# A change to a kernel

A Trainium2 kernel in raw Bass. Each change is traced through the code before it is run; then its result is given, and at the end why.

## The inputs

From the reference program:

~~~python
kernel_name = 'mk_adaln_attn_ffn_d2_seqx_r8_344e35'
~~~

The reference program's inputs, by name, type and shape:

~~~text
x: float32 [8, 128, 128]
cond_1024: float32 [8, 128]
L0_cond_router_W: float32 [256, 8]
L0_cond_router_bias: float32 [8]
L0_cond_w1: float32 [128, 256]
L0_cond_w3: float32 [128, 256]
L0_cond_w2: float32 [256, 128]
L0_cond_W1e: float32 [8, 128, 128]
L0_cond_W2e: float32 [8, 128, 128]
L0_attn_Win_f: float32 [512, 128]
L0_attn_convw_f: float32 [256, 4]
L0_attn_convb_f: float32 [256]
L0_attn_Wx_f: float32 [72, 256]
L0_attn_Wdt_f: float32 [256, 8]
L0_attn_bdt_f: float32 [256]
L0_attn_Alog_f: float32 [256, 32]
L0_attn_Dp_f: float32 [256]
L0_attn_Wout_f: float32 [128, 256]
L0_attn_ln_g_f: float32 [128]
L0_attn_ln_b_f: float32 [128]
L0_attn_Win_b: float32 [512, 128]
L0_attn_convw_b: float32 [256, 4]
L0_attn_convb_b: float32 [256]
L0_attn_Wx_b: float32 [72, 256]
L0_attn_Wdt_b: float32 [256, 8]
L0_attn_bdt_b: float32 [256]
L0_attn_Alog_b: float32 [256, 32]
L0_attn_Dp_b: float32 [256]
L0_attn_Wout_b: float32 [128, 256]
L0_attn_ln_g_b: float32 [128]
L0_attn_ln_b_b: float32 [128]
L0_attn_Wfuse: float32 [128, 256]
L0_attn_bfuse: float32 [128]
L0_cond2_Wx: float32 [128, 128]
L0_cond2_Wh: float32 [128, 128]
L0_cond2_b: float32 [128]
L0_ffn_weight: float32 [128, 128]
L1_cond_Wx: float32 [128, 512]
L1_cond_Wh: float32 [128, 512]
L1_cond_b: float32 [512]
L1_attn_Wr: float32 [128, 128]
L1_attn_Wk: float32 [128, 128]
L1_attn_Wv: float32 [128, 128]
L1_attn_Wo: float32 [128, 128]
L1_attn_decay: float32 [128]
L1_attn_ln_w: float32 [128]
L1_cond2_W1: float32 [128, 128]
L1_cond2_b1: float32 [128]
L1_cond2_W2: float32 [128, 128]
L1_cond2_b2: float32 [128]
L1_ffn_Wr: float32 [128, 8]
L1_ffn_router_bias: float32 [8]
L1_ffn_Wg: float32 [4, 128, 64]
L1_ffn_Wu: float32 [4, 128, 64]
L1_ffn_Wd: float32 [4, 64, 128]
L1_ffn_conv_w: float32 [4, 1, 128]
L1_ffn_conv_b: float32 [128]
~~~

## The kernel

This version passes the check below. Parts that the changes do not touch are left out, as marked.

~~~python
from contextlib import ExitStack
import concourse.bass as bass
from concourse import mybir
F32 = mybir.dt.float32
BF16 = mybir.dt.bfloat16
F16 = mybir.dt.float16
U32 = mybir.dt.uint32
ALU = mybir.AluOpType
ACT = mybir.ActivationFunctionType
AX_X = mybir.AxisListType.X
B, T, D = 8, 128, 128
N = B * T
HALF = N // 2
HB = B // 2
DI, NS, DC, DR = 256, 32, 4, 8
HS, E = 256, 8
G4 = 4
# ... lines 18 to 27 stand in the diff
    for name, width in parts:
        place[name] = (at, at + width)
        at += width
    return place, at
MAMBA = [("WinuT", DI), ("WinzT", DI), ("taps", DC * DI), ("WxBD", 2 * BD), ("WxC", 2 * 3 * NS), ("WdtP", DI),
         ("WoutT", 2 * D), ("Alog", 2 * NS), ("convb", 2), ("bdt", 2), ("Dp", 2), ("ln_g", 1), ("ln_b", 1)]
PACK0, W0 = columns([("xT", N), ("condT", B), ("RWx", E), ("RWt", E), ("rbias", E), ("w1", HS), ("w3", HS),
                     ("w2", HS), ("W1e", E * 128), ("W2e", E * 128)])
PACK1, W1 = columns([(f"{n}_{d}", w) for d in "fb" for n, w in MAMBA]
# ... lines 37 to 44 left out
def build(nc, pack0, pack1, conf, conb, out):
    ctx = ExitStack()
    with ctx:
        scopes = [ctx]
        def sb(name, shape, dt=F32):
            return scopes[-1].enter_context(nc.sbuf_tensor(name, shape, dt))
        def sem(name):
            return ctx.enter_context(nc.semaphore(name))
        p0 = sb("p0", [128, W0])
        p1 = sb("p1", [128, W1])
        cf = sb("cf", [128, WF])
        cb = sb("cb", [128, WB], BF16)
        PS = ctx.enter_context(nc.psum_tensor("PS", [128, 8, 512], F32))
        def w(name):
            for src, place in ((p0, PACK0), (p1, PACK1), (cf, CONF), (cb, CONB)):
                if name in place:
                    a, b = place[name]
                    return src[:, a:b]
            raise KeyError(name)
        xT = w("xT")
        condT = w("condT")
        ident = w("ident")
        meanw = w("mean")
# ... lines 68 to 75 left out
        g1 = sb("g1", [128, B])
        WxLs = sb("WxLs", [128, 4 * D])
        WhLs = sb("WhLs", [128, 4 * D])
        bLs = sb("bLs", [128, D])
        Wh3 = sb("Wh3", [128, 3, 4 * D], BF16)
        wrest = sb("wrest", [128, 4 * D])
# ... lines 82 to 88 stand in the diff
        WfG = sb("WfG", [128, 2, D])
        bF = sb("bF", [128, 1])
        class Router:
            def __init__(self, name, guarded):
                self.guarded = guarded
                self.s = sb(name + "_s", [128, 8, E])
                self.sel = sb(name + "_sel", [128, 8, E])
# ... lines 96 to 108 left out
                self.logits = sem(name + "_logits")
                self.scored = sem(name + "_scored")
                self.step = sem(name + "_step")
                self.turned = sem(name + "_turned")
                self.gates = sem(name + "_gates")
            def act(self, eng, bank):
                eng.wait_ge(self.logits, 1)
                eng.activation(self.s[:, :, :], PS[:, bank, 0:8 * E].rearrange("p (t e) -> p t e", e=E),
                               ACT.Sigmoid).then_inc(self.scored, 1)
            def dve(self, eng, bias, bank):
                done = [0]
                def after(ins):
                    done[0] += 1
                    ins.then_inc(self.step, 1)
                    eng.wait_ge(self.step, done[0])
# ... lines 124 to 126 left out
                for t in range(8):
                    done[0] += 1
                    eng.max(self.top[:, t, :], self.sel[:, t, :]).then_inc(self.step, 1)
                eng.wait_ge(self.step, done[0])
                for t in range(8):
                    done[0] += 1
                    eng.max_index(self.idx[:, t, :], self.top[:, t, :], self.sel[:, t, :]).then_inc(self.step, 1)
# ... lines 134 to 161 left out
            def pe_turn(self, eng, bank):
                n = 1 + 8 + 8 + 7 + (5 if self.guarded else 0) + 1 + 4
                eng.wait_ge(self.step, n)
                turned = PS[0:3 * E, bank, :].bitcast(BF16)
                for t in range(8):
                    mm = eng.transpose(turned[:, t * 128:(t + 1) * 128], self.parts[:, t, :], w("identb"))
                mm.then_inc(self.turned, 1)
# ... lines 169 to 175 left out
        pads = sem("pads")
# ... lines 177 to 185 left out
        eps = sb("eps", [128, 3])
# ... lines 187 to 201 left out
        sq = sb("sq", [128, HALF])
        sd = sb("sd", [128, HALF])
# ... lines 204 to 210 left out
        def seqs(ap):
            return ap.rearrange("p (b t) -> p b t", t=T)
# ... lines 213 to 215 left out
        def pos(eng, s, v):
            if v > 0:
                eng.wait_ge(s, v)
        def side_pe(eng, m, cb, cf):
            X = PS[:, 0 if cf == 0 else XB, :]
# ... lines 221 to 300 left out
        def side_act(eng, m, cb, cf):
            X = PS[:, 0 if cf == 0 else XB, :]
# ... lines 303 to 359 left out
        def side_dve(eng, m, cb, cf):
            X = PS[:, 0 if cf == 0 else XB, :]
# ... lines 362 to 393 left out
            if cb is not None:
                d, th = cb % 2, cb // 2
                if m == 28:
                    eng.wait_ge(k_rstd, 2 * cb + 2)
                    dst = seqs(lnout[d][:, :])
                    eng.tensor_tensor(dst[:, :, ::-1] if d else dst, seqs(cen[:, :]), seqs(sd[:, :]), ALU.mult)\
                       .then_inc(k_n, 1)
                elif m == 30 and d == 1:
                    eng.wait_ge(k_fuse, th + 1)
                    dst = x1[:, :].rearrange("p (t b) -> p b t", b=B)[:, th * HB:(th + 1) * HB, :]
                    eng.scalar_tensor_tensor(dst, seqs(X), bF[:, 0:1], seqs(xT[:, th * HALF:(th + 1) * HALF]),
                                             ALU.add, ALU.add).then_inc(k_x1, 1)
# ... lines 406 to 410 left out
        m_a, m_b, m_act, m_mul, m_acc, m_in, m_rev = (sem("moe_" + n)
# ... lines 412 to 423 left out
        with nc.Block() as block:
            @block.sync
            def _(eng):
                def load(dst, src, place, a, b, name):
                    lo, hi = place[a][0], place[b][1]
                    eng.dma_start(dst[:, lo:hi], src[:, lo:hi]).then_inc(loaded[name], 16)
                load(p0, pack0, PACK0, "xT", "rbias", "tokens")
                load(cb, conb, CONB, "identb", "less_lo", "routing")
                load(p0, pack0, PACK0, "w1", "w2", "shared")
                load(cf, conf, CONF, "iota8", "gate_rows", "consts")
                load(p0, pack0, PACK0, "W1e", "W2e", "experts")
                load(p1, pack1, PACK1, "WinuT_f", "fcb", "weights")
                load(cb, conb, CONB, "pick46", "pick32", "picks")
                for name in loads:
                    eng.wait_ge(loaded[name], 16)
# ... lines 439 to 451 stand in the diff
                    n += 1
                    ins.then_inc(prep_pool, 1)
                def after(ins):
                    did(ins)
                    eng.wait_ge(prep_pool, n)
# ... lines 457 to 468 left out
                for d, tag in enumerate("fb"):
                    did(eng.tensor_scalar(WfG[:, d, :], w("WfT")[:, d * 128:(d + 1) * 128], col("ln_g", d, 0), None,
                                          ALU.mult))
                    for h in range(2):
                        eng.wait_ge(prep_dve, 3)
                        did(eng.tensor_scalar(WoC[:, d, h, :], w("WoutT_" + tag)[:, h * 128:(h + 1) * 128], 0.5,
                                              mwo[:, d, h:h + 1], ALU.mult, ALU.add))
                for th in range(2):
                    if th:
                        L = 3 * D
                        did(eng.tensor_scalar(WxLs[:, 0:L], w("WxL")[:, 0:L], LIFT / 2, None, ALU.mult))
                        did(eng.tensor_scalar(WxLs[:, L:], w("WxL")[:, L:], LIFT, None, ALU.mult))
                        did(eng.tensor_scalar(WhLs[:, 0:L], w("WhL")[:, 0:L], 0.5, None, ALU.mult))
# ... lines 482 to 487 stand in the diff
                            if i < 2:
                                after(eng.tensor_tensor(wrest[:, :], left[:, :], Wh3[:, i, :], ALU.subtract))
                    eng.wait_ge(m_in, th + 1)
                    eng.tensor_copy(uin[1][:, th * HB:(th + 1) * HB, DC - 1:],
                                    uin[0][:, th * HB:(th + 1) * HB, :DC - 2:-1]).then_inc(m_rev, 1)
            POOL_FRONT = 2 * 7
            @block.tensor
            def _(eng):
                eng.wait_ge(loaded["tokens"], 16)
                for t in range(8):
                    eng.matmul(PS[:, 0, t * E:(t + 1) * E], xT[:, t * 128:(t + 1) * 128], w("RWx"),
                               start=(t == 0), stop=False, skip_group_check=True)
                    mm = eng.matmul(PS[:, 0, t * E:(t + 1) * E], condT[:, t:t + 1].to_broadcast([128, 128]),
                                    w("RWt"), start=False, stop=True, skip_group_check=True)
                mm.then_inc(r0.logits, 1)
                def accumulate(j):
# ... lines 504 to 506 left out
                    eng.matmul(PS[:, 6 + th, :], wt, mS[:, j % 2, :], start=(j == first[th]),
                               stop=(j == last[th]), skip_group_check=True).then_inc(m_acc, 1)
                def prepare():
# ... lines 510 to 513 left out
                    for i in range(2):
                        mm = eng.matmul(PS[:, 1, 16:17], w("WfT")[:, i * 128:(i + 1) * 128], col("ln_b", i, 0),
                                        start=(i == 0), stop=(i == 1), skip_group_check=True)
                    mm.then_inc(prep_pe, 1)
                    eng.wait_ge(prep_dve, 2)
                    eng.matmul(PS[:, 1, 24:25], w("ones"), asum[:, :], start=True, stop=True,
                               skip_group_check=True).then_inc(prep_pe, 1)
                    eng.wait_ge(prep_act, 7)
                    eng.matmul(PS[:, 1, 8:8 + B], w("C2T"), c2h[:, :], start=True, stop=True,
                               skip_group_check=True).then_inc(prep_pe, 1)
                eng.wait_ge(loaded["shared"], 16)
                for j, (th, kind, i) in enumerate(units):
                    cols = xT[:, th * HALF:(th + 1) * HALF]
# ... lines 527 to 531 left out
                    eng.matmul(PS[:, 2 + j % 2, :], wt, cols, start=True, stop=True).then_inc(m_a, 1)
                    if (kind, th, i) == ("expert", 0, 0):
                        eng.wait_ge(loaded["routing"], 16)
                        r0.pe_turn(eng, 1)
                        eng.wait_ge(r0.gates, 1)
# ... lines 537 to 554 left out
            def _(eng):
# ... lines 556 to 596 left out
                def did(ins):
                    nonlocal n
                    n += 1
                    ins.then_inc(prep_dve, 1)
                def after(ins):
                    did(ins)
                    eng.wait_ge(prep_dve, n)
# ... lines 604 to 678 left out
        with nc.Block() as block:
# ... lines 680 to 726 left out
            def _(eng):
                def copy_b(c, n, slot):
                    if locate(c, n) is None:
                        return
                    at_least(eng, s_b, c * NS, n + 1)
                    at_least(eng, s_dbu, c * 2 * NS, n * 2 - 2)
                    eng.activation(Bsb[:, slot, :], PS[:, BB, :], ACT.Copy).then_inc(s_bc, 1)
                def decay(c, n, h):
                    if locate(c, n) is None:
                        return
                    cc, nn = locate(c, n)
                    if isinstance(nn, int) and nn == 0:
                        eng.wait_ge(f_far, cc + 1)
                    at_least(eng, s_h, c * 2 * NS, n * 2 - 1 + h)
                    eng.activation(PS[:, AB[h], :], dt_[:, cc % 2, h, :], ACT.Exp,
                                   scale=Aneg[:, cc % 2, bass.ds(nn + h * NS, 1)]).then_inc(s_da, 1)
                def step(c, n, slot):
                    decay(c, n + 1, 0)
                    copy_b(c, n + 2, slot)
                    decay(c, n + 1, 1)
                    if isinstance(n, int):
                        side_act(eng, n, *neighbours(c))
                copy_b(0, 0, 0)
                decay(0, 0, 0)
                copy_b(0, 1, 1)
                decay(0, 0, 1)
                schedule(eng, step)
                for m in range(SLOTS):
                    side_act(eng, m, PASSES - 1, None)
            @block.gpsimd
            def _(eng):
                def step(c, n, slot):
                    if isinstance(n, int) and n == 0:
                        eng.wait_ge(f_dtu, c + 1)
                    at_least(eng, s_bc, c * NS, n + 1)
                    for h in range(2):
                        at_least(eng, s_h, c * 2 * NS, n * 2 - 3 + h)
                        eng.tensor_tensor(dBu[:, 2 * slot + h, :], dtu[:, c % 2, h, :], Bsb[:, slot, :], ALU.mult)\
                           .then_inc(s_dbu, 1)
                schedule(eng, step)
            @block.vector
            def _(eng):
# ... lines 769 to 774 left out
                def scan(c, n, slot, h):
# ... lines 776 to 778 left out
                    eng.tensor_tensor_scan(hst[:, 2 * slot + h, :], PS[:, AB[h], :], dBu[:, 2 * slot + h, :],
                                           0.0, ALU.mult, ALU.add).then_inc(s_h, 1)
                def gated(c):
# ... lines 782 to 804 left out
        x2 = sb("x2", [128, N])
        Hs = sb("Hs", [128, N])
        hp = sb("hp", [128, 2, 2, B], F16)
        gt = sb("gt", [128, 2, 5, B])
        vv = sb("vv", [128, 2, B])
        oo = sb("oo", [128, B])
        tc = sb("tc", [128, B])
        r_mm, r_h, r_ffn, r_x2 = (sem("rnn_" + n) for n in ("mm", "h", "ffn", "x2"))
        l_mm, l_g, l_v, l_c, l_o, l_t, l_h, l_hi, l_lo = (
# ... lines 814 to 819 stand in the diff
                def preload_rnn(c):
                    if c >= 2:
                        eng.wait_ge(r_h, (c - 1) * CH)
                    eng.matmul(PS[:, RB[c % 2], 0:CHB], w("WxR"), x1[:, c * CHB:(c + 1) * CHB], start=True,
                               stop=False, skip_group_check=True)
                def rnn_step(t):
# ... lines 826 to 828 left out
                    eng.matmul(PS[:, RB[c % 2], s * B:(s + 1) * B], w("WhR"),
                               hr[:, (t - 1) * B:t * B] if t else condT, start=False, stop=True,
                               skip_group_check=True).then_inc(r_mm, 1)
                def ternary(c):
                    eng.wait_ge(r_h, (c + 1) * CH)
                    if c:
                        eng.wait_ge(r_x2, c)
                    eng.matmul(PS[:, FB, 0:CHB], wq[:, :], hr[:, c * CHB:(c + 1) * CHB], start=True, stop=True)\
                       .then_inc(r_ffn, 1)
# ... lines 838 to 849 stand in the diff
                               stop=False, skip_group_check=True)
                def lstm_step(t):
                    c, s = divmod(t, CH)
                    def into(g):
                        return gates(c)[:, (s * G4 + g) * B:(s * G4 + g + 1) * B]
                    if t == 0:
                        for g in range(G4):
                            mm = eng.matmul(into(g), WhLs[:, g * 128:(g + 1) * 128], H0[:, :], start=False,
                                            stop=True, skip_group_check=True)
                    else:
                        for part, ready, weights in ((0, l_hi, (0, 1, 2)), (1, l_lo, (0, 1))):
                            eng.wait_ge(ready, t)
                            for i in weights:
                                for g in range(G4):
                                    mm = eng.matmul(into(g), Wh3[:, i, g * 128:(g + 1) * 128],
                                                    hp[:, (t - 1) % 2, part, :], start=False, stop=True,
                                                    skip_group_check=True)
                    mm.then_inc(l_mm, 1)
                preload_rnn(0)
                for c in range(NCH + LAG):
                    for s in range(CH):
                        if c >= LAG:
                            lstm_step((c - LAG) * CH + s)
                        if c < NCH:
                            rnn_step(c * CH + s)
# ... lines 875 to 885 stand in the diff
                    for s in range(CH):
                        if c >= LAG:
                            t = (c - LAG) * CH + s
                            eng.wait_ge(l_mm, t + 1)
                            if t >= 2:
                                eng.wait_ge(l_h, t - 1)
                            eng.activation(gt[:, t % 2, 0:G4, :],
                                           PS[:, LB[c % 2], s * G4 * B:(s + 1) * G4 * B]
                                           .rearrange("p (g b) -> p g b", b=B), ACT.Tanh, scale=1.0 / LIFT)\
                               .then_inc(l_g, 1)
                        if c < NCH:
                            t = c * CH + s
                            eng.wait_ge(r_mm, t + 1)
                            eng.activation(hr[:, t * B:(t + 1) * B], PS[:, RB[c % 2], s * B:(s + 1) * B], ACT.Tanh,
                                           bias=w("bR")).then_inc(r_h, 1)
                        if c >= LAG:
# ... lines 902 to 907 stand in the diff
                for c in range(NCH + LAG):
                    for s in range(CH):
                        if c >= LAG:
                            t = (c - LAG) * CH + s
                            cur, nxt = gt[:, t % 2, :, :], gt[:, (t + 1) % 2, :, :]
                            eng.wait_ge(l_g, t + 1)
                            eng.wait_ge(l_c, t + 1)
                            eng.scalar_tensor_tensor(vv[:, :, :], cur[:, 0:2, :], 1.0, cur[:, 3:5, :],
                                                     ALU.add, ALU.mult).then_inc(l_v, 1)
                            eng.wait_ge(l_v, t + 1)
                            eng.scalar_tensor_tensor(nxt[:, 4, :], vv[:, 1, :], 0.5, vv[:, 0, :],
                                                     ALU.mult, ALU.add).then_inc(l_c, 1)
# ... lines 920 to 924 left out
                            eng.tensor_tensor(Hs[:, t * B:(t + 1) * B], oo[:, :], tc[:, :], ALU.mult)\
                               .then_inc(l_h, 1)
                            eng.wait_ge(l_hi, t + 1)
                            eng.wait_ge(l_h, t + 1)
                            eng.tensor_tensor(hp[:, t % 2, 1, :], Hs[:, t * B:(t + 1) * B], hp[:, t % 2, 0, :],
                                              ALU.subtract).then_inc(l_lo, 1)
                        if s == 0 and 1 <= c <= NCH:
# ... lines 932 to 1102 stand in the diff
    import concourse.bacc as bacc
    from concourse.bass_utils import run_bass_kernel_spmd
    x = {k: np.asarray(v) for k, v in inputs.items()}
    def packed(place, width, parts):
        a = np.zeros((128, width), np.float32)
# ... lines 1108 to 1123 left out
    m1 = {}
# ... lines 1125 to 1158 left out
    pick8 = np.zeros((3 * E, E, 128), np.float32)
    for e in range(E):
        pick8[[e, E + e, 2 * E + e], e, :] = 1
    pickpair = np.concatenate([pick8[:, e, 0:64] for e in range(4)], axis=1)
# ... lines 1163 to 1175 left out
~~~

## The check

Each version is built for the chip and then run in the instruction-level simulator with its race detector on. The run must end, and the outputs must be finite and agree with the reference within bounds. A version can fail by a data race, a semaphore race, a deadlock, NaN or inf, wrong values, a read of memory that it has not written, or a refusal by the build. The simulator fills memory that was never written with NaN and refuses most reads of bytes that still belong to an earlier tile.

## Change 1, to the kernel above

~~~diff
--- before.py
+++ after.py
@@ -18,10 +18,13 @@
 CH = 8
 NCH = T // CH
 CHB = CH * B
+PT = 16
+PW, PIECES = PT * B, T // PT
 QUIET, TURNS = 11, 8
 BD = 3 * NS + DR
 SLOTS = 31
 LIFT = 2.0 ** 14
+LN2 = 0.6931471805599453
 FAR = 1.0e24
 def columns(parts):
     at, place = 0, {}
@@ -82,7 +85,8 @@
         H0 = sb("H0", [128, B])
         dscale = sb("dscale", [128, T])
         dinv = sb("dinv", [128, T])
-        keep = sb("keep", [128, N])
+        keep = sb("keep", [128, PW])
+        bias2 = sb("bias2", [128, E])
         cbh = sb("cbh", [128, 2, 2])
         mwo = sb("mwo", [128, 2, 2])
         WoC = sb("WoC", [128, 2, 2, D])
@@ -439,13 +443,13 @@
             @block.gpsimd
             def _(eng):
                 eng.memset(eps[:, 0:1], 1e-5).then_inc(pads, 1)
-                eng.memset(eps[:, 1:2], 1e-6).then_inc(pads, 1)
+                eng.memset(eps[:, 1:2], 63.5 * LN2).then_inc(pads, 1)
                 eng.memset(eps[:, 2:3], 1.0).then_inc(pads, 1)
                 for d in range(2):
                     eng.memset(uin[d][:, :, 0:DC - 1], 0.0).then_inc(pads, 1)
                 eng.memset(keep[:, :], 1.0).then_inc(pads, 1)
                 eng.wait_ge(pads, 6)
-                eng.memset(seqs(keep[:, :])[:, :, 0:1], 0.0).then_inc(pads, 1)
+                eng.memset(keep[:, :].rearrange("p (b t) -> p b t", t=PT)[:, :, 0:1], 0.0).then_inc(pads, 1)
                 n = 0
                 def did(ins):
                     nonlocal n
@@ -482,6 +486,9 @@
                         after(eng.tensor_copy(WhLs[:, L:], w("WhL")[:, L:]))
                         did(eng.tensor_scalar(bLs[0:G4, :], w("bL")[0:G4, :], w("gate_lift")[0:G4, :], None, ALU.mult))
                         did(eng.tensor_scalar(H0[:, :], condT, LIFT, None, ALU.mult))
+                        did(eng.tensor_scalar(w("WoT"), w("WoT"), w("ln_w"), None, ALU.mult))
+                        did(eng.tensor_scalar(w("Wd"), w("Wd"), 0.5, None, ALU.mult))
+                        did(eng.tensor_scalar(bias2[:, :], w("frb"), 2.0, None, ALU.mult))
                         for i in range(3):
                             left = WhLs if i == 0 else wrest
                             after(eng.tensor_copy(Wh3[:, i, :], left[:, :]))
@@ -814,6 +821,256 @@
             sem("lstm_" + n) for n in ("mm", "g", "v", "c", "o", "t", "h", "hi", "lo"))
         RB, LB, FB = (0, 1), (2, 3), 4
         LAG = 2
+        TAIL, AFTER = 34, 34
+        PAD = (DC - 1) * B
+        x3 = sb("x3", [128, N])
+        vp = sb("vp", [128, PAD + N])
+        res = sb("res", [128, N])
+        def pair(name, shape, dt=F32):
+            return [sb(f"{name}{i}", shape, dt) for i in range(2)]
+        rr, kk, kv, kvs, cum, st, yy, sq2, rb, at, cva, cvb, m46, m7 = (
+            pair("tail_" + n, [128, PW]) for n in (
+                "r", "k", "kv", "kvs", "cum", "state", "y", "sq", "rstd", "attn", "conv", "tap", "pass", "relu"))
+        var, lf, rs, nt, nu = (pair("tail_" + n, [128, 1]) for n in ("var", "lf", "rs", "nt", "nu"))
+        tl, s2, sel2, top8, ha, hb, hs, cb2_, rest2 = (
+            pair("tail_" + n, [128, E]) for n in ("tl", "s2", "sel", "top", "ha", "hb", "hs", "comb", "rest"))
+        idx8 = pair("tail_idx", [128, 8], U32)
+        idf2, den2 = pair("tail_idf", [128, 2]), pair("tail_den", [128, 1])
+        parts2 = pair("tail_parts", [128, 3 * E], BF16)
+        gT2 = pair("tail_gT", [3 * E, PW], BF16)
+        tg, m1_, m3_ = (pair("tail_" + n, [128, 2 * PW]) for n in ("tg", "gu", "gated"))
+        t_kv, t_r, t_k, t_v, t_kvs, t_car, t_cum, t_st, t_yy, t_sq, t_ms, t_n, t_y0, t_o, t_rb, t_at, t_x3, t_vv = (
+            sem("tail_" + n) for n in ("kv_mm", "r", "k", "kv", "kvs", "carry", "cum", "state", "y", "sq", "ms",
+                                       "newton", "guess", "wo", "rb", "attn", "x3", "v"))
+        t_lg, t_tl, t_rt, t_tr, t_gT, t_gu, t_tg, t_m1, t_m2, t_pick, t_m3, t_acc, t_cv, t_pass, t_sum, t_res = (
+            sem("tail_" + n) for n in ("logits", "tl", "route", "turned", "gT", "gu", "tg", "m1", "m2", "pick", "m3",
+                                       "acc", "conv", "pass", "sum", "res"))
+        t_dn, t_pass46, v_pad = sem("tail_den"), sem("tail_pass46"), sem("v_pad")
+        stored = sem("stored")
+        AB4, AB5, AB6, AB7 = (PS[:, i, :] for i in (4, 5, 6, 7))
+        NEWTON, ROUTE = 11, 13
+        def tail_at(part, eng, t):
+            for p in range(PIECES):
+                k = t - PT * (p + 1)
+                if 0 <= k < TAIL:
+                    part(eng, p, k)
+        def bt(ap):
+            return ap.rearrange("p (b t) -> p b t", t=PT)
+        def tb(ap):
+            return ap.rearrange("p (t b) -> p b t", b=B)
+        def tail_pe(eng, p, k):
+            i, S = p % 2, slice(p * PW, (p + 1) * PW)
+            V = slice(PAD + p * PW, PAD + (p + 1) * PW)
+            if k in (0, 1, 2):
+                if k == 0:
+                    eng.wait_ge(l_h, (p + 1) * PT)
+                    pos(eng, t_at, p)
+                elif k == 1:
+                    eng.wait_ge(t_r, p + 1)
+                else:
+                    eng.wait_ge(t_k, p + 1)
+                eng.matmul(AB5[:, k * PW:(k + 1) * PW], w(("WrT", "WkT", "WvT")[k]), Hs[:, S], start=True, stop=True,
+                           skip_group_check=True).then_inc(t_kv, 1)
+            elif k == 10:
+                eng.wait_ge(t_sq, p + 1)
+                pos(eng, t_gT, p)
+                eng.matmul(AB4[:, 128:129], sq2[i][:, :], meanw[:, 0:1], start=True, stop=True,
+                           skip_group_check=True).then_inc(t_ms, 1)
+            elif k == 14:
+                eng.wait_ge(t_v, p + 1)
+                eng.matmul(AB5[:, 0:PW], w("WoT"), yy[i][:, :], start=True, stop=True, skip_group_check=True)
+            elif k == 15:
+                eng.wait_ge(t_n, NEWTON * (p + 1))
+                eng.matmul(AB5[:, PW:2 * PW], rs[i][:, :].to_broadcast([128, 128]), ident, start=True, stop=True,
+                           skip_group_check=True).then_inc(t_o, 1)
+            elif k == 17:
+                eng.wait_ge(t_vv, p + 1)
+                eng.matmul(AB4[:, 136:136 + E], vp[:, V], w("fWr"), start=True, stop=True, skip_group_check=True)\
+                   .then_inc(t_lg, 1)
+            elif 18 <= k < 22:
+                q = k - 18
+                pos(eng, t_res, p)
+                mm = eng.matmul(AB7[:, q * PW:(q + 1) * PW], w("Wg" if q < 2 else "Wu")[:, q % 2 * 128:(q % 2 + 1) * 128],
+                                vp[:, V], start=True, stop=True, skip_group_check=True)
+                if q == 3:
+                    mm.then_inc(t_gu, 1)
+            elif k == 25:
+                eng.wait_ge(t_rt, ROUTE * (p + 1))
+                eng.transpose(PS[0:3 * E, 4, 192:256].bitcast(BF16), parts2[i][:, :], w("identb")).then_inc(t_tr, 1)
+            elif k == 26:
+                eng.wait_ge(t_gT, p + 1)
+                pos(eng, t_pass, p)
+                for q, sel in enumerate((w("pickpair")[0:3 * E, 0:128], w("pickpair")[0:3 * E, 128:256],
+                                         w("pick46")[0:3 * E, :], w("pick8")[0:3 * E, 7 * 128:8 * 128])):
+                    mm = eng.matmul(AB6[:, q * PW:(q + 1) * PW], sel, gT2[i][:, :], start=True, stop=True,
+                                    skip_group_check=True)
+                mm.then_inc(t_pick, 1)
+            elif k == 32:
+                eng.wait_ge(t_m3, p + 1)
+                for q in range(2):
+                    mm = eng.matmul(AB7[:, 0:PW], w("Wd")[:, q * 128:(q + 1) * 128], m3_[i][:, q * PW:(q + 1) * PW],
+                                    start=(q == 0), stop=(q == 1), skip_group_check=True)
+                mm.then_inc(t_acc, 1)
+        def tail_act(eng, p, k):
+            i = p % 2
+            if k == 0:
+                eng.wait_ge(t_kv, 3 * p + 1)
+                eng.activation(rr[i][:, :], AB5[:, 0:PW], ACT.Tanh, scale=0.5 / LIFT).then_inc(t_r, 1)
+            elif k == 1:
+                eng.wait_ge(t_kv, 3 * p + 2)
+                eng.activation(kk[i][:, :], AB5[:, PW:2 * PW], ACT.Copy, scale=1.0 / (LIFT * LIFT)).then_inc(t_k, 1)
+            elif k == 9:
+                eng.wait_ge(t_yy, p + 1)
+                eng.activation(sq2[i][:, :], yy[i][:, :], ACT.Square).then_inc(t_sq, 1)
+            elif k == 11:
+                eng.wait_ge(t_n, NEWTON * p + 2)
+                eng.activation(rs[i][:, :], lf[i][:, :], ACT.Exp, scale=-0.5 * LN2 / 2 ** 23, bias=eps[:, 1:2])\
+                   .then_inc(t_y0, 1)
+            elif k == 15:
+                eng.wait_ge(t_o, p + 1)
+                eng.activation(rb[i][:, :], AB5[:, PW:2 * PW], ACT.Copy).then_inc(t_rb, 1)
+            elif k == 17:
+                eng.wait_ge(t_lg, p + 1)
+                eng.activation(tl[i][:, :], AB4[:, 136:136 + E], ACT.Tanh, scale=0.5).then_inc(t_tl, 1)
+            elif k == 22:
+                eng.wait_ge(t_gu, p + 1)
+                eng.activation(tg[i][:, :], AB7[:, 0:2 * PW], ACT.Tanh, scale=0.5).then_inc(t_tg, 1)
+            elif k == 25:
+                eng.wait_ge(t_tr, p + 1)
+                eng.activation(gT2[i][:, :], PS[0:3 * E, 4, 192:256].bitcast(BF16), ACT.Copy).then_inc(t_gT, 1)
+        def tail_dve(eng, p, k):
+            i = p % 2
+            V = slice(PAD + p * PW, PAD + (p + 1) * PW)
+            def newton(n, ins):
+                ins.then_inc(t_n, 1)
+                eng.wait_ge(t_n, NEWTON * p + n)
+            def route(n, ins):
+                ins.then_inc(t_rt, 1)
+                eng.wait_ge(t_rt, ROUTE * p + n)
+            if k == 2:
+                eng.wait_ge(t_kv, 3 * p + 3)
+                eng.wait_ge(t_k, p + 1)
+                eng.tensor_tensor(kv[i][:, :], kk[i][:, :], AB5[:, 2 * PW:3 * PW], ALU.mult).then_inc(t_v, 1)
+            elif k == 4:
+                eng.wait_ge(t_kvs, p + 1)
+                if p:
+                    eng.tensor_tensor(bt(kvs[i][:, :])[:, :, 0:1], bt(kvs[i][:, :])[:, :, 0:1],
+                                      bt(cum[1 - i][:, :])[:, :, PT - 1:PT], ALU.add).then_inc(t_car, 1)
+            elif k == 5:
+                pos(eng, t_car, p)
+                eng.tensor_tensor_scan(cum[i][:, :], keep[:, :], kvs[i][:, :], 0.0, ALU.mult, ALU.add)\
+                   .then_inc(t_cum, 1)
+            elif k == 8:
+                eng.wait_ge(t_st, p + 1)
+                eng.scalar_tensor_tensor(tb(yy[i][:, :]), tb(rr[i][:, :]), 1.0, bt(st[i][:, :]), ALU.add, ALU.mult)\
+                   .then_inc(t_yy, 1)
+            elif k == 10:
+                eng.wait_ge(t_ms, p + 1)
+                newton(1, eng.tensor_scalar(var[i][:, :], AB4[:, 128:129], 4e-6, None, ALU.add))
+                newton(2, eng.tensor_copy(lf[i][:, :], var[i][:, :].bitcast(U32)))
+            elif k in (12, 13, 14):
+                n = 3 * (k - 12) + 2
+                eng.wait_ge(t_y0, p + 1)
+                newton(n + 1, eng.scalar_tensor_tensor(nt[i][:, :], rs[i][:, :], var[i][:, 0:1], rs[i][:, :],
+                                                       ALU.mult, ALU.mult))
+                newton(n + 2, eng.tensor_scalar(nu[i][:, :], nt[i][:, :], -0.5, 1.5, ALU.mult, ALU.add))
+                newton(n + 3, eng.tensor_tensor(rs[i][:, :], rs[i][:, :], nu[i][:, :], ALU.mult))
+            elif k == 15:
+                eng.wait_ge(t_rb, p + 1)
+                eng.tensor_tensor(at[i][:, :], rb[i][:, :], AB5[:, 0:PW], ALU.mult).then_inc(t_at, 1)
+            elif k == 17:
+                eng.wait_ge(t_tl, p + 1)
+                route(1, eng.tensor_scalar(s2[i][:, :], tl[i][:, :], 1.0, None, ALU.add))
+                route(2, eng.tensor_tensor(sel2[i][:, :], s2[i][:, :], bias2[:, :], ALU.add))
+            elif k == 18:
+                route(3, eng.max(top8[i][:, :], sel2[i][:, :]))
+                route(4, eng.max_index(idx8[i][:, :], top8[i][:, :], sel2[i][:, :]))
+            elif k == 19:
+                route(5, eng.tensor_copy(idf2[i][:, :], idx8[i][:, 0:2]))
+                for h, dst in enumerate((ha[i], hb[i])):
+                    route(6 + h, eng.scalar_tensor_tensor(dst[:, :], w("iota8"), idf2[i][:, h:h + 1], s2[i][:, :],
+                                                          ALU.is_equal, ALU.mult))
+            elif k == 20:
+                route(8, eng.tensor_tensor(hs[i][:, :], ha[i][:, :], hb[i][:, :], ALU.add))
+                route(9, eng.tensor_reduce(den2[i][:, :], hs[i][:, :], AX_X, ALU.add))
+                eng.tensor_scalar(den2[i][:, :], den2[i][:, :], 2e-9, None, ALU.add).then_inc(t_dn, 1)
+            elif k == 21:
+                eng.wait_ge(t_dn, 3 * p + 1)
+                eng.reciprocal(den2[i][:, :], den2[i][:, :]).then_inc(t_dn, 1)
+                eng.wait_ge(t_dn, 3 * p + 2)
+                eng.tensor_scalar(cb2_[i][:, :], hs[i][:, :], den2[i][:, 0:1], None, ALU.mult).then_inc(t_dn, 1)
+                eng.wait_ge(t_dn, 3 * p + 3)
+                route(10, eng.tensor_copy(parts2[i][:, 0:E], cb2_[i][:, :]))
+            elif k == 22:
+                route(11, eng.tensor_tensor(rest2[i][:, :], cb2_[i][:, :], parts2[i][:, 0:E], ALU.subtract))
+                route(12, eng.tensor_copy(parts2[i][:, E:2 * E], rest2[i][:, :]))
+                route(13, eng.tensor_tensor(parts2[i][:, 2 * E:], rest2[i][:, :], parts2[i][:, E:2 * E],
+                                            ALU.subtract))
+            elif k == 24:
+                eng.wait_ge(t_tg, p + 1)
+                eng.scalar_tensor_tensor(m1_[i][:, :], tg[i][:, :], 1.0, AB7[:, 0:2 * PW], ALU.add, ALU.mult)\
+                   .then_inc(t_m1, 1)
+            elif k == 27:
+                eng.wait_ge(t_m1, p + 1)
+                eng.tensor_tensor(m1_[i][:, :], m1_[i][:, :], AB7[:, 2 * PW:], ALU.mult).then_inc(t_m2, 1)
+            elif k == 31:
+                eng.wait_ge(t_m2, p + 1)
+                eng.wait_ge(t_pick, p + 1)
+                eng.tensor_tensor(m3_[i][:, :], m1_[i][:, :], AB6[:, 0:2 * PW], ALU.mult).then_inc(t_m3, 1)
+            elif k == 32:
+                eng.tensor_tensor(m46[i][:, :], vp[:, V], AB6[:, 2 * PW:3 * PW], ALU.mult).then_inc(t_pass46, 1)
+                eng.scalar_tensor_tensor(m7[i][:, :], vp[:, V], 0.0, AB6[:, 3 * PW:], ALU.max, ALU.mult)\
+                   .then_inc(t_pass, 1)
+            elif k == 33:
+                eng.wait_ge(t_sum, 2 * p + 2)
+                eng.wait_ge(t_acc, p + 1)
+                eng.tensor_tensor(res[:, p * PW:(p + 1) * PW], cva[i][:, :], AB7[:, 0:PW], ALU.add).then_inc(t_res, 1)
+        def tail_pool(eng, p, k):
+            i, S = p % 2, slice(p * PW, (p + 1) * PW)
+            V = slice(PAD + p * PW, PAD + (p + 1) * PW)
+            ts = slice(p * PT, (p + 1) * PT)
+            a0 = PACK1["fcw"][0]
+            if k == 3:
+                if p == 0:
+                    eng.memset(vp[:, 0:PAD], 0.0).then_inc(v_pad, 1)
+                eng.wait_ge(t_v, p + 1)
+                eng.tensor_tensor(bt(kvs[i][:, :]), tb(kv[i][:, :]),
+                                  dinv[:, ts].unsqueeze(1).to_broadcast([128, B, PT]), ALU.mult).then_inc(t_kvs, 1)
+            elif k == 6:
+                eng.wait_ge(t_cum, p + 1)
+                eng.tensor_tensor(bt(st[i][:, :]), bt(cum[i][:, :]),
+                                  dscale[:, ts].unsqueeze(1).to_broadcast([128, B, PT]), ALU.mult).then_inc(t_st, 1)
+            elif k == 16:
+                eng.wait_ge(t_at, p + 1)
+                eng.tensor_tensor(x3[:, S], x2[:, S], at[i][:, :], ALU.add).then_inc(t_x3, 1)
+                eng.wait_ge(t_x3, p + 1)
+                eng.tensor_tensor(vp[:, V].rearrange("p (t b) -> p t b", b=B), x3[:, S].rearrange("p (t b) -> p t b", b=B),
+                                  g1[:, :].unsqueeze(1).to_broadcast([128, PT, B]), ALU.mult).then_inc(t_vv, 1)
+            elif k == 17:
+                n = 8 * p
+                def did(ins):
+                    nonlocal n
+                    n += 1
+                    ins.then_inc(t_cv, 1)
+                    eng.wait_ge(t_cv, n)
+                def tap(dst, q, second):
+                    src, by = vp[:, p * PW + q * B:(p + 1) * PW + q * B], p1[:, a0 + q:a0 + q + 1]
+                    if second is None:
+                        return eng.tensor_scalar(dst[i][:, :], src, by, None, ALU.mult)
+                    return eng.tensor_scalar(dst[i][:, :], src, by, second, ALU.mult, ALU.add)
+                eng.wait_ge(v_pad, 1)
+                eng.wait_ge(t_vv, p + 1)
+                did(tap(cva, 0, w("fcb")))
+                for q in range(1, DC):
+                    did(tap(cvb, q, None))
+                    did(eng.tensor_tensor(cva[i][:, :], cva[i][:, :], cvb[i][:, :], ALU.add))
+                did(eng.tensor_tensor(cva[i][:, :], cva[i][:, :], x3[:, S], ALU.add))
+            elif k == 32:
+                eng.wait_ge(t_pass46, p + 1)
+                eng.tensor_tensor(cva[i][:, :], cva[i][:, :], m46[i][:, :], ALU.add).then_inc(t_sum, 1)
+                eng.wait_ge(t_pass, p + 1)
+                eng.wait_ge(t_sum, 2 * p + 1)
+                eng.tensor_tensor(cva[i][:, :], cva[i][:, :], m7[i][:, :], ALU.add).then_inc(t_sum, 1)
         with nc.Block() as block:
             @block.tensor
             def _(eng):
@@ -838,12 +1095,12 @@
                 def gates(c):
                     return PS[:, LB[c % 2], 0:G4 * CHB]
                 def preload_bias(c):
+                    eng.wait_ge(r_x2, c + 1)
                     if c >= 2:
                         eng.wait_ge(l_g, (c - 1) * CH)
                     eng.matmul(gates(c), bLs[0:G4, :], w("gate_rows")[0:G4, :], start=True, stop=False,
                                skip_group_check=True)
                 def preload_gate(c, g):
-                    eng.wait_ge(r_x2, c + 1)
                     eng.matmul(gates(c).rearrange("p (s g b) -> p s g b", g=G4, b=B)[:, :, g, :],
                                WxLs[:, g * 128:(g + 1) * 128],
                                x2[:, c * CHB:(c + 1) * CHB].rearrange("p (s b) -> p s b", b=B), start=False,
@@ -875,11 +1132,16 @@
                         if 1 <= c <= NCH:
                             if s == 0:
                                 ternary(c - 1)
+                            elif s == 1:
                                 preload_bias(c - 1)
-                            elif s <= G4:
-                                preload_gate(c - 1, s - 1)
+                            elif s <= G4 + 1:
+                                preload_gate(c - 1, s - 2)
                         if s == CH - 2 and c + 1 < NCH:
                             preload_rnn(c + 1)
+                        if c >= LAG:
+                            tail_at(tail_pe, eng, (c - LAG) * CH + s)
+                for t in range(T, T + AFTER):
+                    tail_at(tail_pe, eng, t)
             @block.scalar
             def _(eng):
                 for c in range(NCH + LAG):
@@ -902,6 +1164,9 @@
                             t = (c - LAG) * CH + s
                             eng.wait_ge(l_c, t + 2)
                             eng.activation(tc[:, :], gt[:, (t + 1) % 2, 4, :], ACT.Tanh, scale=0.5).then_inc(l_t, 1)
+                            tail_at(tail_act, eng, t)
+                for t in range(T, T + AFTER):
+                    tail_at(tail_act, eng, t)
             @block.vector
             def _(eng):
                 eng.memset(gt[:, 0, 4, :], 0.0).then_inc(l_c, 1)
@@ -932,171 +1197,20 @@
                             span = slice((c - 1) * CHB, c * CHB)
                             eng.wait_ge(r_ffn, c)
                             eng.tensor_tensor(x2[:, span], x1[:, span], PS[:, FB, 0:CHB], ALU.add).then_inc(r_x2, 1)
-        rr = sb("rr", [128, N])
-        kvs = sb("kvs", [128, N])
-        cum = sb("cum", [128, N])
-        yy = sb("yy", [128, N])
-        x3 = sb("x3", [128, N])
-        PAD = (DC - 1) * B
-        vp = sb("vp", [128, PAD + N])
-        res = sb("res", [128, N])
-        tG = sb("tG", [128, 2, 512])
-        tM = sb("tM", [128, 2, 512])
-        tS = sb("tS", [128, 2, 512])
-        r1 = Router("r1", guarded=False)
-        a_mm, a_act, a_dve, a_cum, a_ms, a_sd, a_y, a_o = (
-            sem("attn_" + n) for n in ("mm", "act", "dve", "cum", "ms", "sd", "y", "o"))
-        e_a, e_b, e_g, e_act, e_mul, e_acc, e_x, e_res = (
-            sem("ffn_" + n) for n in ("a", "b", "g", "act", "mul", "acc", "x", "res"))
-        v_pad = sem("v_pad")
-        v_in = sem("v_in")
-        stored = sem("stored")
-        def bt(ap):
-            return ap.rearrange("p (b t) -> p b t", t=T)
-        def tb(ap):
-            return ap.rearrange("p (t b) -> p b t", b=B)
-        def half(ap, h):
-            return ap[:, h * 512:(h + 1) * 512]
-        with nc.Block() as block:
-            @block.tensor
-            def _(eng):
-                for h in range(2):
-                    if h:
-                        eng.wait_ge(a_act, 2 * h)
-                        eng.wait_ge(a_dve, 2 * h - 1)
-                    for bank, name in ((0, "WrT"), (1, "WkT"), (2, "WvT")):
-                        eng.matmul(PS[:, bank, :], w(name), half(Hs, h), start=True, stop=True).then_inc(a_mm, 1)
-                for h in range(2):
-                    eng.wait_ge(a_ms, h + 1)
-                    eng.matmul(PS[:, 3 + h, :], meanw, half(kvs, h), start=True, stop=True).then_inc(a_mm, 1)
-                for h in range(2):
-                    eng.wait_ge(a_y, 3 * h + 3)
-                    eng.matmul(PS[:, 5 + h, :], w("WoT"), half(yy, h), start=True, stop=True).then_inc(a_o, 1)
-                eng.wait_ge(v_in, 2)
-                for t in range(8):
-                    mm = eng.matmul(PS[:, 0, t * E:(t + 1) * E], vp[:, PAD + t * 128:PAD + (t + 1) * 128], w("fWr"),
-                                    start=(t == 0), stop=True, skip_group_check=True)
-                mm.then_inc(r1.logits, 1)
-                for j in range(4):
-                    h, pair = j // 2, j % 2
-                    cols = vp[:, PAD + h * 512:PAD + (h + 1) * 512]
-                    if j >= 1:
-                        eng.wait_ge(e_act, j)
-                        eng.wait_ge(e_mul, 2 * j)
-                    eng.matmul(PS[:, 2, :], w("Wg")[:, pair * 128:(pair + 1) * 128], cols, start=True, stop=True)\
-                       .then_inc(e_a, 1)
-                    eng.matmul(PS[:, 3, :], w("Wu")[:, pair * 128:(pair + 1) * 128], cols, start=True, stop=True)\
-                       .then_inc(e_b, 1)
-                    if j == 0:
-                        r1.pe_turn(eng, 1)
-                        eng.wait_ge(r1.gates, 1)
-                    eng.matmul(PS[:, 4, :], w("pickpair")[0:3 * E, pair * 128:(pair + 1) * 128],
-                               r1.gT[:, h * 512:(h + 1) * 512], start=True, stop=True).then_inc(e_g, 1)
-                    eng.wait_ge(e_mul, 2 * j + 2)
-                    eng.matmul(PS[:, 5, :] if h == 0 else PS[:, 6, :], w("Wd")[:, pair * 128:(pair + 1) * 128],
-                               tS[:, j % 2, :], start=(pair == 0), stop=(pair == 1)).then_inc(e_acc, 1)
-                for h in range(2):
-                    if h:
-                        eng.wait_ge(e_res, 9)
-                    eng.matmul(PS[:, 7, :], w("pick46")[0:3 * E, :], r1.gT[:, h * 512:(h + 1) * 512],
-                               start=True, stop=True).then_inc(e_x, 1)
-                    eng.matmul(PS[:, 0, :], w("pick8")[0:3 * E, 7 * 128:8 * 128], r1.gT[:, h * 512:(h + 1) * 512],
-                               start=True, stop=True).then_inc(e_x, 1)
-            @block.scalar
-            def _(eng):
-                for h in range(2):
-                    eng.wait_ge(a_mm, 3 * h + 1)
-                    eng.activation(half(rr, h), PS[:, 0, :], ACT.Sigmoid, scale=1.0 / LIFT).then_inc(a_act, 1)
-                    eng.wait_ge(a_mm, 3 * h + 2)
-                    if h:
-                        eng.wait_ge(a_dve, 1)
-                    eng.activation(half(yy, h), PS[:, 1, :], ACT.Copy, scale=1.0 / (LIFT * LIFT)).then_inc(a_act, 1)
-                for h in range(2):
-                    eng.wait_ge(a_cum, 3 + h)
-                    eng.activation(half(kvs, h), half(yy, h), ACT.Square).then_inc(a_ms, 1)
-                for h in range(2):
-                    eng.wait_ge(a_mm, 6 + h + 1)
-                    eng.activation(half(kvs, h), PS[:, 3 + h, :], ACT.Sqrt, bias=eps[:, 1:2]).then_inc(a_sd, 1)
-                r1.act(eng, 0)
-                for j in range(4):
-                    eng.wait_ge(e_a, j + 1)
-                    if j >= 2:
-                        eng.wait_ge(e_mul, 2 * j - 3)
-                    eng.activation(tG[:, j % 2, :], PS[:, 2, :], ACT.Silu).then_inc(e_act, 1)
-            @block.vector
-            def _(eng):
-                eng.memset(vp[:, 0:PAD], 0.0).then_inc(v_pad, 1)
-                for h in range(2):
-                    eng.wait_ge(a_act, 2 * h + 2)
-                    eng.wait_ge(a_mm, 3 * h + 3)
-                    eng.tensor_tensor(half(yy, h), half(yy, h), PS[:, 2, :], ALU.mult).then_inc(a_dve, 1)
-                    eng.wait_ge(a_dve, 2 * h + 1)
-                    ts = slice(h * 64, (h + 1) * 64)
-                    eng.tensor_tensor(bt(kvs[:, :])[:, :, ts], tb(half(yy, h)),
-                                      dinv[:, ts].unsqueeze(1).to_broadcast([128, B, 64]), ALU.mult)\
-                       .then_inc(a_dve, 1)
-                eng.wait_ge(a_dve, 4)
-                eng.tensor_tensor_scan(cum[:, :], keep[:, :], kvs[:, :], 0.0, ALU.mult, ALU.add).then_inc(a_cum, 1)
-                eng.wait_ge(a_cum, 1)
-                eng.tensor_tensor(bt(cum[:, :]), bt(cum[:, :]), dscale[:, :].unsqueeze(1).to_broadcast([128, B, T]),
-                                  ALU.mult).then_inc(a_cum, 1)
-                eng.wait_ge(a_cum, 2)
-                for h in range(2):
-                    eng.tensor_tensor(tb(half(yy, h)), tb(half(rr, h)), bt(cum[:, :])[:, :, h * 64:(h + 1) * 64],
-                                      ALU.mult).then_inc(a_cum, 1)
-                for h in range(2):
-                    eng.wait_ge(a_sd, h + 1)
-                    eng.reciprocal(half(kvs, h), half(kvs, h)).then_inc(a_y, 1)
-                    eng.wait_ge(a_y, 3 * h + 1)
-                    eng.tensor_scalar(half(yy, h), half(yy, h), w("ln_w"), None, ALU.mult).then_inc(a_y, 1)
-                    eng.wait_ge(a_y, 3 * h + 2)
-                    eng.tensor_tensor(half(yy, h), half(yy, h), half(kvs, h), ALU.mult).then_inc(a_y, 1)
-                for h in range(2):
-                    eng.wait_ge(a_o, h + 1)
-                    eng.tensor_tensor(half(x3, h), half(x2, h), PS[:, 5 + h, :], ALU.add).then_inc(v_pad, 1)
-                    eng.wait_ge(v_pad, h + 2)
-                    eng.tensor_tensor(vp[:, PAD + h * 512:PAD + (h + 1) * 512].rearrange("p (t b) -> p t b", b=B),
-                                      half(x3, h).rearrange("p (t b) -> p t b", b=B),
-                                      g1[:, :].unsqueeze(1).to_broadcast([128, 64, B]), ALU.mult).then_inc(v_in, 1)
-                r1.dve(eng, w("frb"), 1)
-                for j in range(4):
-                    eng.wait_ge(e_act, j + 1)
-                    eng.wait_ge(e_b, j + 1)
-                    eng.tensor_tensor(tM[:, j % 2, :], tG[:, j % 2, :], PS[:, 3, :], ALU.mult).then_inc(e_mul, 1)
-                    eng.wait_ge(e_mul, 2 * j + 1)
-                    eng.wait_ge(e_g, j + 1)
-                    if j >= 2:
-                        eng.wait_ge(e_acc, j - 1)
-                    eng.tensor_tensor(tS[:, j % 2, :], tM[:, j % 2, :], PS[:, 4, :], ALU.mult).then_inc(e_mul, 1)
-                n = 0
-                def after(ins):
-                    nonlocal n
-                    n += 1
-                    ins.then_inc(e_res, 1)
-                    eng.wait_ge(e_res, n)
-                a0 = PACK1["fcw"][0]
-                for h in range(2):
-                    o = half(res, h)
-                    v = vp[:, PAD + h * 512:PAD + (h + 1) * 512]
-                    def tap(k):
-                        return vp[:, h * 512 + k * B:(h + 1) * 512 + k * B], p1[:, a0 + k:a0 + k + 1]
-                    after(eng.tensor_scalar(o, tap(0)[0], tap(0)[1], w("fcb"), ALU.mult, ALU.add))
-                    for k in range(1, DC):
-                        after(eng.scalar_tensor_tensor(o, tap(k)[0], tap(k)[1], o, ALU.mult, ALU.add))
-                    after(eng.tensor_tensor(o, o, half(x3, h), ALU.add))
-                    eng.wait_ge(e_acc, 2 * h + 2)
-                    after(eng.tensor_tensor(o, o, PS[:, 5 + h, :], ALU.add))
-                    eng.wait_ge(e_x, 2 * h + 2)
-                    after(eng.tensor_tensor(tM[:, 0, :], v, PS[:, 7, :], ALU.mult))
-                    after(eng.scalar_tensor_tensor(tM[:, 1, :], v, 0.0, PS[:, 0, :], ALU.max, ALU.mult))
-                    after(eng.tensor_tensor(o, o, tM[:, 0, :], ALU.add))
-                    after(eng.tensor_tensor(o, o, tM[:, 1, :], ALU.add))
+                        if c >= LAG:
+                            tail_at(tail_dve, eng, (c - LAG) * CH + s)
+                for t in range(T, T + AFTER):
+                    tail_at(tail_dve, eng, t)
+            @block.gpsimd
+            def _(eng):
+                for t in range(T + AFTER):
+                    tail_at(tail_pool, eng, t)
             @block.sync
             def _(eng):
-                for h in range(2):
-                    eng.wait_ge(e_res, 10 * (h + 1))
-                    eng.dma_start(half(out, h), half(res, h)).then_inc(stored, 16)
-                eng.wait_ge(stored, 32)
+                for p in range(PIECES):
+                    eng.wait_ge(t_res, p + 1)
+                    eng.dma_start(out[:, p * PW:(p + 1) * PW], res[:, p * PW:(p + 1) * PW]).then_inc(stored, 16)
+                eng.wait_ge(stored, 16 * PIECES)
 def kernel(**inputs):
     import numpy as np
     import ml_dtypes
~~~

### Trace

1. The hunks, in order.
   - Constants PT=16, PW=128, PIECES=8, LN2.
   - `keep` shrinks to [128,128]; `bias2` is new.
   - `eps[:,1:2]` becomes 63.5·LN2; the zeroed columns of `keep` follow PT.
   - Pool gains three `did` lines on WoT, Wd and `bias2`.
   - New tail buffers in pairs, about 38 semaphores, and `tail_pe/act/dve/pool` on banks 4-7.
   - `preload_bias` moves to s==1 and takes the `r_x2` wait; the gates move to s=2..5.
   - `tail_at` is called on PE, ACT, DVE and Pool, with 34 drain ticks.
   - The old final block and router r1 go. The store becomes eight DMAs.

2. Setup. `pads` still gets six increments before `wait_ge(pads, 6)`. Could the three `did` lines disturb POOL_FRONT = 14? They sit in `if th:`, behind the front part, and `after` waits on the live n. WoT and Wd are read only in the last block, behind the block end. The only printed reader of `eps[:,1:2]` was the deleted Sqrt; side_act is partly left out, so nothing is concluded from it.

3. Space. Removed: rr, kvs, cum, yy (16 KiB), tG/tM/tS (12 KiB), 3.5 KiB of keep, and r1. Added: 14 pairs of 512 B (14 KiB), three pairs of 1 KiB (6 KiB) and small tiles. The total falls. Semaphores grow by about 38-24 = 14; the Trainium skill gives 256 per core, and the full count cannot be formed.

4. Ticks. Piece p runs k = t-16(p+1), 0..33. For p=7 the last tick is 128+33=161, and T+AFTER-1=161. Piece 0 starts at t=16. No stage is cut off. Tick k of p is also k-16 of p+1 and k-32 of p+2; `tail_at` visits the smaller p first.

5. Bank 4 is shared: FB columns 0:64, ms at 128, logits at 136:144, transpose at 192:256. Does PE write bank 4 while DVE reads FB? Ternary is issued at s=0, and the DVE add at s=0 comes after its `l_lo`, so `lstm_step` alone does not order it. Bank 4 tail writes fall at k=10 (s=2), k=17 and k=25 (s=1), all after `preload_bias`, whose new `eng.wait_ge(r_x2, c + 1)` covers that add. With c=4, PE passes s=1 only when r_x2≥4. After c=NCH there is no ternary. Closed.

6. Reverse direction: does ternary hit a tail read of bank 4? The ACT read at k=17 is followed by DVE waiting `t_tl`, then later DVE `l_lo` increments that PE awaits before the next s=0. The `var` read at k=10 has `newton(1)` and later LSTM increments behind it. The ACT read at k=25 is covered by PE's `t_gT` wait at k=26. At that tick p+1 has k=10, visited afterwards, with `pos(t_gT, p)` satisfied. Ordered.

7. Bank 5. k=0 waits `t_at` ≥ p; k=1 waits `t_r`; k=2 waits `t_k`; DVE reads and raises `t_v`; k=14 waits `t_v`; k=15 waits 11(p+1) on `t_n`; ACT copies after `t_o`; DVE reads after `t_rb`. One engine at a time. Bank 6: k=26 waits `t_pass` ≥ p and the readers wait `t_pick`. Bank 7: k=18 waits `t_res` ≥ p, ACT waits `t_gu`, DVE waits `t_tg`, and k=32 waits `t_m3`, which follows both m1 multiplies. No overlap.

8. Counters. NEWTON: 2 at k=10, then three at each of k=12,13,14 = 11. ROUTE: 2+2+3+2+1+3 = 13. `t_dn`: three per piece. `t_cv`: 1+6+1 = 8. `t_sum`: two. For p=3 the ACT guess waits 35; DVE has raised 33+2 and then stalls on `t_y0`. Exact. Each of these semaphores is raised by a single engine.

9. Can the engines block each other? At k=15 DVE waits ACT, ACT waits PE, and PE waits DVE's k=14. ACT's `l_c` wait before its tail is met by DVE before DVE's tail. At tick 17 of piece p, DVE k=33 of p-1 needs `t_sum` 2p (Pool tick 16, fed by DVE tick 16) and `t_acc` (PE tick 16). PE k=18 needs `t_res` ≥ p from tick 17. `preload_bias` makes PE at s=1 await a DVE add of s=0, which needs ternary at s=0 and DVE's earlier work. Every wait points to an earlier tick, or to earlier work in the same tick.

10. Buffer reuse. `kv` is rewritten at p+2: DVE waited `t_kvs` for p. `cum[1-i]` is read at k=4 and rewritten a piece later. `cva` is rewritten by Pool at tick 49 behind `t_at` for p+2, raised by DVE after its k=33. `m46`/`m7`: DVE saw `t_sum` 2p+2. `at`: the same wait covers Pool's read. `gT2`: the `t_rt` chain passes through PE. `vp[:,0:24]` is set at k=3 of p=0 and `v_pad` is awaited; later taps read p·128+8q, all written. DVE reads vp at k=32 behind t_vv→t_lg→t_tl.

11. Values. Tanh(x/2)+1 doubles sigmoid, so y doubles: mean of 4y² plus 4e-6 matches the removed 1e-6 inside the root. The guess exp(-0.5·LN2·bits/2^23+63.5·LN2) equals 2^(-(bits/2^23-127)/2), within about 3%; three Newton steps take that to fp32 level. lhsT = rs broadcast with rhs = ident gives out[m,n]=rs[n], a per-token scale. ln_w sits in WoT's input rows. Routing: scores, bias and epsilon are all doubled, so the ratios hold. SiLU's half is in Wd. The scan restarts at t=0 of each piece with the carry added into its first element, and piece 0 adds none. The conv adds taps 0..3, fcb and x3, as before.

12. Operands. Every DVE instruction has at most one PSUM tensor; Pool touches only SBUF; ACT's transposed bf16 from PSUM is a read, which the PSUM page permits. The transpose output is 24×128 bf16, 64 words, even and aligned. `max` sees 8 elements. The bank 5 to 7 outputs reach column 512 at most.

13. Weighing. No fault was followed to a failure. The riskiest new access is the tail's use of bank 4 beside FB, closed by the `r_x2` wait moved into `preload_bias`. What remains is the left-out side_act code and the Pool instruction forms. The forecast is that the check is met.

Verdict before the run: it passes the check (chance of passing: 84 in 100).

### Result

The version passed the check.

## Why change 1 passed

A near version failed with a data race:

~~~text
PsumBankConflict: PSUM bank conflict (core 0): PE WRITE(PS) and the earlier DVE READ(PS) both use PSUM bank 4, partitions 0-31, and nothing orders them: the earlier instruction is DVE instruction #791 and engine PE is only synchronized with DVE instructions through #790.
Prior Instruction I-10267 : DVE TensorScalarPtr wait:S[tail_ms]>=1 out=[dt.float32@tail_var0_set:[[1, 128], [1, 1]]] in=[dt.float32@PS_set+2176:[[4096, 128], [1, 1]], 0.000004] op0=AluOpType.add reverse0=False op1=AluOpType.bypass reverse1=False apply_transpose=False is_tensor_scalar_addr=False is_scalar_tensor_tensor=False is_tensor_tensor_scan=False negate_second_output=False  update:S[tail_newton]++1
[cut]
~~~

From that version to this one (the hunks that bear on the fault; 12 others are left out):

~~~diff
--- before.py
+++ after.py
@@ -862,22 +862,25 @@
             i, S = p % 2, slice(p * PW, (p + 1) * PW)
             V = slice(PAD + p * PW, PAD + (p + 1) * PW)
-            if k == 0:
-                eng.wait_ge(l_h, (p + 1) * PT)
-                pos(eng, t_v, p)
-                for q, name in enumerate(("WrT", "WkT", "WvT")):
-                    mm = eng.matmul(AB5[:, q * PW:(q + 1) * PW], w(name), Hs[:, S], start=True, stop=True,
-                                    skip_group_check=True)
-                mm.then_inc(t_kv, 1)
-            elif k == 7:
+            if k in (0, 1, 2):
+                if k == 0:
+                    eng.wait_ge(l_h, (p + 1) * PT)
+                    pos(eng, t_at, p)
+                elif k == 1:
+                    eng.wait_ge(t_r, p + 1)
+                else:
+                    eng.wait_ge(t_k, p + 1)
+                eng.matmul(AB5[:, k * PW:(k + 1) * PW], w(("WrT", "WkT", "WvT")[k]), Hs[:, S], start=True, stop=True,
+                           skip_group_check=True).then_inc(t_kv, 1)
+            elif k == 10:
                 eng.wait_ge(t_sq, p + 1)
                 pos(eng, t_gT, p)
                 eng.matmul(AB4[:, 128:129], sq2[i][:, :], meanw[:, 0:1], start=True, stop=True,
                            skip_group_check=True).then_inc(t_ms, 1)
-            elif k == 12:
-                pos(eng, t_pass, p)
-                eng.matmul(AB6[:, 0:PW], w("WoT"), yy[i][:, :], start=True, stop=True, skip_group_check=True)
-            elif k == 13:
+            elif k == 14:
+                eng.wait_ge(t_v, p + 1)
+                eng.matmul(AB5[:, 0:PW], w("WoT"), yy[i][:, :], start=True, stop=True, skip_group_check=True)
+            elif k == 15:
                 eng.wait_ge(t_n, NEWTON * (p + 1))
-                eng.matmul(AB6[:, PW:2 * PW], rs[i][:, :].to_broadcast([128, 128]), ident, start=True, stop=True,
+                eng.matmul(AB5[:, PW:2 * PW], rs[i][:, :].to_broadcast([128, 128]), ident, start=True, stop=True,
                            skip_group_check=True).then_inc(t_o, 1)
             elif k == 17:
@@ -944,27 +948,27 @@
                 ins.then_inc(t_rt, 1)
                 eng.wait_ge(t_rt, ROUTE * p + n)
-            if k == 0:
-                eng.wait_ge(t_r, p + 1)
+            if k == 2:
+                eng.wait_ge(t_kv, 3 * p + 3)
                 eng.wait_ge(t_k, p + 1)
                 eng.tensor_tensor(kv[i][:, :], kk[i][:, :], AB5[:, 2 * PW:3 * PW], ALU.mult).then_inc(t_v, 1)
-            elif k == 2:
+            elif k == 4:
                 eng.wait_ge(t_kvs, p + 1)
                 if p:
                     eng.tensor_tensor(bt(kvs[i][:, :])[:, :, 0:1], bt(kvs[i][:, :])[:, :, 0:1],
                                       bt(cum[1 - i][:, :])[:, :, PT - 1:PT], ALU.add).then_inc(t_car, 1)
-            elif k == 3:
+            elif k == 5:
                 pos(eng, t_car, p)
                 eng.tensor_tensor_scan(cum[i][:, :], keep[:, :], kvs[i][:, :], 0.0, ALU.mult, ALU.add)\
                    .then_inc(t_cum, 1)
-            elif k == 5:
+            elif k == 8:
                 eng.wait_ge(t_st, p + 1)
                 eng.scalar_tensor_tensor(tb(yy[i][:, :]), tb(rr[i][:, :]), 1.0, bt(st[i][:, :]), ALU.add, ALU.mult)\
                    .then_inc(t_yy, 1)
-            elif k == 7:
+            elif k == 10:
                 eng.wait_ge(t_ms, p + 1)
                 newton(1, eng.tensor_scalar(var[i][:, :], AB4[:, 128:129], 4e-6, None, ALU.add))
                 newton(2, eng.tensor_copy(lf[i][:, :], var[i][:, :].bitcast(U32)))
-            elif k in (10, 11, 12):
-                n = 3 * (k - 10) + 2
+            elif k in (12, 13, 14):
+                n = 3 * (k - 12) + 2
                 eng.wait_ge(t_y0, p + 1)
                 newton(n + 1, eng.scalar_tensor_tensor(nt[i][:, :], rs[i][:, :], var[i][:, 0:1], rs[i][:, :],
~~~

The tight place is bank 4, which holds `PS[:, FB, 0:CHB]` and the column 128 that DVE reads for `var`. PE rewrites the bank in `ternary` at s=0. `lstm_step` just before it waits `l_lo` ≥ t, and DVE raises that value at tick t-1 ahead of that tick's tail work.

In the near version the read stood at `elif k == 7`. For piece 0 that is tick 23, s=7: the `l_lo` increment is the last DVE instruction before the read, and `ternary` comes at tick 24. This fits the message: PE is "only synchronized with DVE instructions through #790", while the read of `tail_var0` is #791. The message does not name the PE instruction; `ternary` is the likely one.

Here the read stands at `elif k == 10`, tick 26, s=2. The next `ternary` is at tick 32, where `lstm_step` waits `l_lo` ≥ 32. DVE raises that at tick 31, after the read, whose completion `newton(1, ...)` has already awaited.

The rule comes from the message and from the Trainium skill's PSUM page: two engines on one bank and quadrant need an order, even at different columns. On a chip the near version's overlap could raise a collision (not run).

The trace in hindsight. The forecast was right. Step 6 decided it: "The `var` read at k=10 has `newton(1)` and later LSTM increments behind it" is the order the near version lacked. The recounts hold: NEWTON 11, ROUTE 13, `t_cv` 8, 38-24=14 semaphores, last tick 161.

Step 13 ranked the FB read against later tail writes as riskiest; the near run broke in the opposite direction, which step 6 closed in one clause without the tick numbers. Step 11's doubled epsilon rests on left-out Router lines. Steps 2 and 3 left open side_act's use of `eps[:, 1:2]` and the full semaphore count. The pass settles for the checker that values and build are accepted, and says nothing of the chip.

To carry over. When staged work of one engine shares a PSUM bank with a periodic write of another, compare the tick of each read with the semaphore value the writer last awaits: a read placed after that increment in the same tick is not covered by it.
